# A change to a kernel

A Trainium2 kernel in Tile. Each change is traced through the code before it is run; then its result is given, and at the end why.

## The inputs

From the reference program:

~~~python
kernel_name = 'mk_adj_preln_d2_adj_256_8f8e17'
def setup_inputs(seed: int = 0):
    np.random.seed(seed)
    _w = jnp.asarray
    def _rec_inputs():
        import jax
        import jax.numpy as jnp
        _gk = jax.random.key(seed)
        x = -0.0005207 + 1.001 * jax.random.normal(jax.random.fold_in(_gk, 1), (8, 2048, 256), jnp.float32)
        _w = (1.0 + jnp.arange(2048, dtype=jnp.float32)) ** -0.5
        _w = _w / _w.mean()
        _pij = jnp.clip(0.0078125 * _w[:, None] * _w[None, :], 0.0, 1.0)
        _a = jax.random.uniform(jax.random.fold_in(_gk, 2), (2048, 2048)) < _pij
        adj = _a.astype(jnp.int32)
        return x, adj
    x, adj = _rec_inputs()
    def _L0_gnn_setup():
        import jax, jax.numpy as jnp
        import numpy as np
        import math
        CHUNK = 256
        NUM_HEADS = 4
        EPS = 1e-05
        key = jax.random.key(seed)
        ks = jax.random.split(key, 12)
        B, N, F = (4, 2048, 256)
        x = jax.random.normal(ks[0], (B, N, F), dtype=jnp.float32)
        adj_matrix = jax.random.randint(ks[1], (N, N), 0, 2, dtype=jnp.int32)
        s = 1.0 / math.sqrt(F)
        Wq = jax.random.normal(ks[2], (F, F), dtype=jnp.float32) * s
        bq = jnp.zeros((F,), dtype=jnp.float32)
        Wk = jax.random.normal(ks[3], (F, F), dtype=jnp.float32) * s
        bk = jnp.zeros((F,), dtype=jnp.float32)
        Wv = jax.random.normal(ks[4], (F, F), dtype=jnp.float32) * s
        bv = jnp.zeros((F,), dtype=jnp.float32)
        Wo = jax.random.normal(ks[5], (F, F), dtype=jnp.float32) * s
        bo = jnp.zeros((F,), dtype=jnp.float32)
        gamma = jnp.ones((F,), dtype=jnp.float32)
        beta = jnp.zeros((F,), dtype=jnp.float32)
        return {'x': x, 'adj_matrix': adj_matrix, 'Wq': Wq, 'bq': bq, 'Wk': Wk, 'bk': bk, 'Wv': Wv, 'bv': bv, 'Wo': Wo, 'bo': bo, 'gamma': gamma, 'beta': beta}
    _L0_gnn_all = _L0_gnn_setup()
    _L0_gnn_in = {k: v for k, v in _L0_gnn_all.items() if k in ('Wq', 'bq', 'Wk', 'bk', 'Wv', 'bv', 'Wo', 'bo', 'gamma', 'beta', )}
    del _L0_gnn_all
    def _L1_gnn_setup():
        import jax, jax.numpy as jnp
        import numpy as np
        IN_F = 256
        OUT_F = 256
        ALPHA = 0.01
        NEG_INF = -1000000000.0
        key = jax.random.key(seed)
        k_inp, k_adj, k_W, k_a = jax.random.split(key, 4)
        inp = jax.random.normal(k_inp, (8, 2048, IN_F), dtype=jnp.float32)
        adj = jax.random.randint(k_adj, (2048, 2048), 0, 2, dtype=jnp.int32)
        gain = 1.414
        lim_W = gain * np.sqrt(6.0 / (IN_F + OUT_F))
        W = jax.random.uniform(k_W, (IN_F, OUT_F), minval=-lim_W, maxval=lim_W, dtype=jnp.float32)
        lim_a = gain * np.sqrt(6.0 / (2 * OUT_F + 1))
        a = jax.random.uniform(k_a, (2 * OUT_F, 1), minval=-lim_a, maxval=lim_a, dtype=jnp.float32)
        return {'inp': inp, 'adj': adj, 'W': W, 'a': a}
    _L1_gnn_all = _L1_gnn_setup()
    _L1_gnn_in = {k: v for k, v in _L1_gnn_all.items() if k in ('W', 'a', )}
    del _L1_gnn_all
    return {
        "x": x,
        "adj": adj,
        "L0_gnn_Wq": _L0_gnn_in["Wq"],
        "L0_gnn_bq": _L0_gnn_in["bq"],
        "L0_gnn_Wk": _L0_gnn_in["Wk"],
        "L0_gnn_bk": _L0_gnn_in["bk"],
        "L0_gnn_Wv": _L0_gnn_in["Wv"],
        "L0_gnn_bv": _L0_gnn_in["bv"],
        "L0_gnn_Wo": _L0_gnn_in["Wo"],
        "L0_gnn_bo": _L0_gnn_in["bo"],
        "L0_gnn_gamma": _L0_gnn_in["gamma"],
        "L0_gnn_beta": _L0_gnn_in["beta"],
        "L1_gnn_W": _L1_gnn_in["W"],
        "L1_gnn_a": _L1_gnn_in["a"],
    }
~~~

## The kernel

This version passes the check below.

~~~python
from contextlib import ExitStack
import concourse.bass as bass
import concourse.tile as tile
from concourse import mybir
from concourse.masks import make_identity
from concourse._compat import with_exitstack
F32 = mybir.dt.float32
BF16 = mybir.dt.bfloat16
I32 = mybir.dt.int32
I8 = mybir.dt.int8
AF = mybir.ActivationFunctionType
ALU = mybir.AluOpType
AX = mybir.AxisListType
PSUM = bass.MemoryType.PSUM
P = 128
EPS = 1e-5
HEADS = 4
CHUNK = 256
CLIP = 10.0
SLOPE = 0.01
SHIFT = 30.0
@with_exitstack
def gnn_two_layers(
    ctx: ExitStack,
    tc: tile.TileContext,
    x: bass.AP,
    adj: bass.AP,
    wq: bass.AP,
    bq: bass.AP,
    wk: bass.AP,
    bk: bass.AP,
    wv: bass.AP,
    bv: bass.AP,
    wo: bass.AP,
    bo: bass.AP,
    gamma: bass.AP,
    beta: bass.AP,
    w1: bass.AP,
    a1: bass.AP,
    out: bass.AP,
):
    nc = tc.nc
    B, N, F = x.shape
    FC = F // P
    DH = F // HEADS
    NP = HEADS // 2
    NT = N // P
    NB = 512
    TB = NB // P
    NNB = N // NB
    NCH = N // CHUNK
    KT = CHUNK // P
    SC = float(DH) ** 0.5
    assert F == 256 and DH == 64 and N % NB == 0 and KT == 2
    const = ctx.enter_context(tc.tile_pool(name="const", bufs=1))
    xpool = ctx.enter_context(tc.tile_pool(name="xpool", bufs=2))
    small = ctx.enter_context(tc.tile_pool(name="small", bufs=4))
    ps = ctx.enter_context(tc.tile_pool(name="ps", bufs=2, space=PSUM))
    def ps_s():
        return ps.tile([P, 2, 512], F32, tag="s", name="ps_s")
    def ps_n():
        return ps.tile([P, 512], F32, tag="n", name="ps_n")
    def ps_t():
        return ps.tile([P, 512], F32, tag="t", name="ps_t")
    turn_about = [False, 0]
    def ps_m():
        if turn_about[0]:
            turn_about[1] += 1
            if turn_about[1] % 2:
                return ps_n()
        return ps_t()
    nc.scalar.preload_act_table_set("natural_log_exp_and_others")
    work = ctx.enter_context(tc.tile_pool(name="work", bufs=2, reuse_waits="tile"))
    ident = const.tile([P, P], F32, name="ident")
    make_identity(nc, ident)
    ident_b = const.tile([P, P], BF16, name="ident_b")
    nc.vector.tensor_copy(ident_b, ident)
    neghalf = const.tile([P, TB], F32, name="neghalf")
    nc.gpsimd.memset(neghalf, -0.5)
    negshift = const.tile([P, 1], F32, name="negshift")
    nc.gpsimd.memset(negshift, -SHIFT)
    ones = const.tile([P, DH], F32, name="ones")
    nc.gpsimd.memset(ones, 1.0)
    wqT = const.tile([P, FC, F], F32, name="wqT")
    wkT = const.tile([P, FC, F], F32, name="wkT")
    wvT = const.tile([P, FC, F], F32, name="wvT")
    woT = const.tile([P, FC, F], F32, name="woT")
    w1s = const.tile([P, FC, F + 2], F32, name="w1s")
    bounds = [const.tile([P, NT, NB], I8, name=f"bound{nb}") for nb in range(NNB)]
    lone = const.tile([P, NT], F32, name="lone")
    missing = const.tile([P, NT, 2], F32, name="missing")
    g = const.tile([P, NT, F + 1], F32, name="g")
    nc.gpsimd.memset(g[:, :, F:F + 1], 1.0)
    def row(src):
        return bass.AP(tensor=src.tensor, offset=src.offset, ap=[[0, P], [1, F]])
    def row_bcast(src, name):
        t = const.tile([P, F], F32, name=name)
        nc.sync.dma_start(t, row(src))
        return t
    def column(src, name):
        t = const.tile([P, FC], F32, name=name)
        nc.sync.dma_start(t, src.rearrange("(c p) -> p c", p=P))
        return t
    def load_x(b, nb, tag, bufs):
        t = xpool.tile([P, TB, F], F32, tag=tag, name=tag, bufs=bufs)
        nc.sync.dma_start(t, x[b, nb * NB:(nb + 1) * NB, :].rearrange("(t p) f -> p t f", p=P))
        return t
    def hn_tile(name="hn"):
        return work.tile([P, 2, F], F32, tag="hn", name=name, bufs=5)
    def first(piece):
        piece.first = True
        return piece
    def load_weight(w):
        raw = hn_tile("raw")
        nc.sync.dma_start(raw, w.rearrange("(c p) f -> p c f", p=P))
        return raw
    def turn_weight(raw, wT):
        pt = ps_m()
        for di in range(FC):
            for do in range(FC):
                k = di * FC + do
                nc.tensor.transpose(pt[:, k * P:(k + 1) * P], raw[:, do, di * P:(di + 1) * P], ident)
        nc.vector.tensor_copy(wT.rearrange("p c f -> p (c f)"), pt)
    HALF = N // 2
    def load_rows(t, half):
        rows = xpool.tile([P, HALF], I32, tag="x", name="rows", bufs=NNB)
        nc.sync.dma_start(rows, adj[t * P:(t + 1) * P, half * HALF:(half + 1) * HALF])
        return rows
    def missing_of(rows, t, half):
        z = work.tile([P, HALF], BF16, tag="hn", name="z", bufs=5)
        nc.vector.tensor_scalar(
            z, rows, 0.0, 0.0, op0=ALU.is_equal, op1=ALU.add, accum_out=missing[:, t, half:half + 1]
        )
        return z
    def turn_missing(z):
        pt = ps.tile([P, 8, P], BF16, tag="t", name="ps_z")
        for k in range(8):
            nc.tensor.transpose(pt[:, k, :], z[:, k * P:(k + 1) * P], ident_b)
        return pt
    def keep_bounds(pt, t, half):
        nc.scalar.activation(
            bounds[t // TB][:, half * 8:(half + 1) * 8, (t % TB) * P:(t % TB + 1) * P], pt, AF.Copy,
            scale=-2.0 * CLIP * SC, bias=CLIP * SC,
        )
    def find_lone():
        nc.vector.tensor_reduce(lone, missing, AX.X, ALU.add)
        nc.vector.tensor_scalar(lone, lone, float(N), None, op0=ALU.is_equal)
    def adjacency(t0):
        got = {}
        parts = [(t0 + i, half) for i in range(TB) for half in range(2)]
        def load(i):
            got[i] = load_rows(*parts[i])
        def find(i):
            got[i] = missing_of(got[i], *parts[i])
        def turn(i):
            got[i] = turn_missing(got[i])
        def keep(i):
            keep_bounds(got.pop(i), *parts[i])
        todo = {}
        for i in range(len(parts)):
            for at, piece in ((2 * i - 4, load), (2 * i, find), (2 * i, turn)):
                todo.setdefault(at, []).append(lambda piece=piece, i=i: piece(i))
            todo.setdefault(2 * i + 1, []).append(first(lambda i=i: keep(i)))
        return todo
    def norm_stats(t4, mv, tiles):
        for t in tiles:
            stats = small.tile([P, 6], F32, tag="stats", name="stats")
            nc.vector.bn_stats(stats, t4[:, t, :])
            nc.vector.bn_aggr(mv[:, t, :], stats)
    def norm_power(mv, rn):
        ve = small.tile([P, TB], F32, tag="ve", name="ve", bufs=2)
        nc.vector.tensor_scalar_add(ve, mv[:, :, 1], EPS)
        nc.gpsimd.tensor_tensor(rn[:, 0, :], ve, neghalf, op=ALU.pow)
    def norm_shift(mv, rn):
        nc.vector.scalar_tensor_tensor(
            rn[:, 1, :], mv[:, :, 0], -1.0, rn[:, 0, :], op0=ALU.mult, op1=ALU.mult
        )
    def norm_tiles(tag, bufs):
        mv = small.tile([P, TB, 2], F32, tag="mv", name="mv")
        rn = small.tile([P, 2, TB], F32, tag=tag, name=tag, bufs=bufs)
        return mv, rn
    def normed(t4, rn, t2):
        hn = hn_tile()
        for i in range(2):
            t = 2 * t2 + i
            nc.scalar.activation(
                hn[:, i, :], t4[:, t, :], AF.Relu, bias=rn[:, 1, t:t + 1], scale=rn[:, 0, t:t + 1]
            )
        return hn
    def transposed(hns, c):
        pt = ps_m()
        for t in range(TB):
            nc.tensor.transpose(pt[:, t * P:(t + 1) * P], hns[t // 2][:, t % 2, c * P:(c + 1) * P], ident)
        return pt
    class Projection:
        def __init__(self, b):
            self.b = b
            self.q = self.k = self.v = None
            self.x, self.mv, self.rn, self.hns, self.hT = {}, {}, {}, {}, {}
        def load(self, nb):
            self.x[nb] = load_x(self.b, nb, "xp", 2)
        def stats(self, nb, tiles):
            if tiles[0] == 0:
                self.mv[nb], self.rn[nb] = norm_tiles("krn", 2 * NNB)
            norm_stats(self.x[nb], self.mv[nb], tiles)
            if tiles[-1] == TB - 1:
                norm_power(self.mv[nb], self.rn[nb])
        def shift(self, nb):
            norm_shift(self.mv[nb], self.rn[nb])
        def norm(self, nb, t2):
            self.hns.setdefault(nb, []).append(normed(self.x[nb], self.rn[nb], t2))
        def turn(self, nb, c):
            if c == 0:
                self.hT[nb] = work.tile([P, FC, NB], F32, tag="hT", name="hT")
            pt = transposed(self.hns[nb], c)
            if c == 0:
                nc.vector.tensor_copy(self.hT[nb][:, 0, :], pt)
            else:
                nc.scalar.activation(self.hT[nb][:, 1, :], pt, AF.Copy)
        def tiles(self):
            self.q = [work.tile([P, N], F32, tag=f"q{i}", name=f"q{i}", bufs=1) for i in range(NP)]
            self.k = [work.tile([P, N], F32, tag=f"k{i}", name=f"k{i}", bufs=1) for i in range(NP)]
        def qk(self, nb):
            cols = slice(nb * NB, (nb + 1) * NB)
            for w, b_c, dst in ((wqT, bq_c, self.q), (wkT, bk_c, self.k)):
                for do in range(FC):
                    pp = ps_m()
                    for di in range(FC):
                        nc.tensor.matmul(
                            pp, w[:, di, do * P:(do + 1) * P], self.hT[nb][:, di, :],
                            start=di == 0, stop=di == FC - 1,
                        )
                    nc.scalar.activation(dst[do][:, cols], pp, AF.Identity, bias=b_c[:, do:do + 1])
        def values(self, nb):
            if self.v is None:
                self.v = work.tile([P, NT, F], F32, tag="v", name="v", bufs=1)
            for t2 in range(TB // 2):
                pp = ps_m()
                for i in range(2):
                    t = 2 * t2 + i
                    for di in range(FC):
                        nc.tensor.matmul(
                            pp[:, i * F:(i + 1) * F], self.hT[nb][:, di, t * P:(t + 1) * P], wvT[:, di, :],
                            start=di == 0, stop=di == FC - 1,
                        )
                t0 = nb * TB + 2 * t2
                nc.vector.tensor_tensor(
                    self.v[:, t0:t0 + 2, :], pp.rearrange("p (i f) -> p i f", i=2),
                    bv_r[:, None, :].to_broadcast([P, 2, F]), op=ALU.add,
                )
    SYNC = mybir.DependencyInfo(mybir.DependencyClass.Sync, mybir.DependencyReason.DATA)
    def fence(before, after):
        nop = nc.sync.nop()
        for x in before:
            tc.add_manual_dep(nop.ins, x.ins.name, SYNC, reason="both write one bank of PSUM")
        for x in after:
            tc.add_manual_dep(x.ins, nop.ins.name, SYNC, reason="both write one bank of PSUM")
    class Attention:
        STEPS = [(nb, p, j) for nb in range(NNB) for p in range(NP) for j in range(NCH)]
        def __init__(self, proj):
            self.q, self.k, self.v = proj.q, proj.k, proj.v
            self.s, self.e, self.both, self.num, self.total, self.rz, self.ctxT = ({} for _ in range(7))
        def logits(self, n, i, kt):
            nb, p, j = self.STEPS[n]
            rows = slice(i * DH, (i + 1) * DH)
            for c in range(2):
                at = (j * KT + kt) * P + c * DH
                nc.tensor.matmul(
                    self.s[n][i][c * DH:(c + 1) * DH, kt, :], self.k[p][rows, at:at + DH],
                    self.q[p][rows, nb * NB:(nb + 1) * NB], start=True, stop=True,
                )
        def values(self, n, half, kt, start=False, stop=False):
            nb, p, j = self.STEPS[n]
            rows = slice(half * DH, (half + 1) * DH)
            made = []
            for i in range(2):
                h = 2 * p + i
                made.append(nc.tensor.matmul(
                    self.num[n][i * DH:(i + 1) * DH, :], self.v[rows, j * KT + kt, h * DH:(h + 1) * DH],
                    self.e[n][rows, i * KT + kt, :], start=start, stop=stop,
                ))
            return made
        def sums(self, n, half, start=False, stop=False):
            rows = slice(half * DH, (half + 1) * DH)
            return [
                nc.tensor.matmul(
                    self.total[n][i * DH:(i + 1) * DH, :], ones[rows, :], self.both[n][rows, i, :],
                    start=start, stop=stop,
                )
                for i in range(2)
            ]
        def products(self, n, m):
            if n is not None:
                self.s[n] = [ps_s() for _ in range(2)]
            if m is not None:
                self.num[m] = ps_n()
            if n is not None and m is not None:
                self.logits(n, 0, 0)
                self.values(m, 1, 0, start=True)
                self.logits(n, 0, 1)
                upper = self.values(m, 1, 1)
                self.total[m] = ps_t()
                lower_sums = self.sums(m, 0, start=True)
                self.logits(n, 1, 0)
                lower = self.values(m, 0, 0)
                self.logits(n, 1, 1)
                self.values(m, 0, 1, stop=True)
                upper_sums = self.sums(m, 1, stop=True)
                fence(upper, lower)
                fence(lower_sums, upper_sums)
            elif n is not None:
                for kt in range(KT):
                    for i in range(2):
                        self.logits(n, i, kt)
            elif m is not None:
                nb, p, j = self.STEPS[m]
                for kt in range(KT):
                    for i in range(2):
                        h = 2 * p + i
                        nc.tensor.matmul(
                            self.num[m][i * DH:(i + 1) * DH, :],
                            self.v[:, j * KT + kt, h * DH:(h + 1) * DH], self.e[m][:, i * KT + kt, :],
                            start=kt == 0, stop=kt == KT - 1,
                        )
                self.total[m] = ps_t()
                for i in range(2):
                    nc.tensor.matmul(
                        self.total[m][i * DH:(i + 1) * DH, :], ones, self.both[m][:, i, :],
                        start=True, stop=True,
                    )
        def exponentials(self, n, i):
            nb, p, j = self.STEPS[n]
            if i == 0:
                self.e[n] = work.tile([P, 2 * KT, NB], F32, tag="e", name="e", bufs=3)
            e = self.e[n][:, i * KT:(i + 1) * KT, :]
            nc.vector.scalar_tensor_tensor(
                e, self.s[n][i], -CLIP * SC, bounds[nb][:, j * KT:(j + 1) * KT, :], op0=ALU.max, op1=ALU.min
            )
            nc.scalar.activation(e, e, AF.Exp, scale=1.0 / SC)
        def add(self, n):
            self.both[n] = work.tile([P, 2, NB], F32, tag="both", name="both")
            e = self.e[n].rearrange("p (i k) q -> p k i q", k=KT)
            nc.gpsimd.tensor_tensor(self.both[n], e[:, 0], e[:, 1], op=ALU.add)
        def invert(self, n):
            rz = self.rz[n] = work.tile([P, NB], F32, tag="rz", name="rz", bufs=3)
            nc.scalar.activation(rz, self.total.pop(n), AF.Ln)
            nc.scalar.activation(rz, rz, AF.Exp, scale=-1.0)
            del self.e[n], self.both[n]
        def scale(self, n):
            nb, p, j = self.STEPS[n]
            num, rz = self.num.pop(n), self.rz[n]
            if (p, j) == (0, 0):
                self.ctxT[nb] = work.tile([P, NP, NB], F32, tag="ctx", name="ctxT")
            dst = self.ctxT[nb][:, p, :] if j == 0 else rz
            nc.vector.tensor_tensor(dst, num, rz, op=ALU.mult)
        def gather(self, n):
            nb, p, j = self.STEPS[n]
            rz = self.rz.pop(n)
            if j > 0:
                dst = self.ctxT[nb][:, p, :]
                nc.gpsimd.tensor_tensor(dst, dst, rz, op=ALU.add)
        def period(self, n):
            steps = len(self.STEPS)
            front = n if n < steps else None
            back = n - 2 if 0 <= n - 2 < steps else None
            close = n - 3 if 0 <= n - 3 < steps else None
            self.products(front, back)
            if close is not None:
                self.scale(close)
            if front is not None:
                self.exponentials(front, 0)
            if 0 <= n - 1 < steps:
                self.add(n - 1)
            if back is not None:
                self.invert(back)
            if front is not None:
                self.exponentials(front, 1)
            if close is not None:
                self.gather(close)
    class Between:
        def __init__(self, nb, proj, attention, sd, sums):
            self.nb, self.proj, self.attention, self.sd, self.sums = nb, proj, attention, sd, sums
            self.hn0, self.pp, self.hns = {}, {}, []
        def load(self):
            self.x4 = load_x(self.proj.b, self.nb, "x", NNB)
        def residual(self, t2):
            self.hn0[t2] = normed(self.x4, self.proj.rn[self.nb], t2)
        def output(self, t2):
            ctxT = self.attention.ctxT[self.nb]
            pp = self.pp[t2] = ps_m()
            for i in range(2):
                t = 2 * t2 + i
                for c in range(FC):
                    nc.tensor.matmul(
                        pp[:, i * F:(i + 1) * F], ctxT[:, c, t * P:(t + 1) * P], woT[:, c, :],
                        start=c == 0, stop=c == FC - 1,
                    )
        def take(self, t2):
            if t2 == 0:
                self.o4 = work.tile([P, TB, F], F32, tag="o4", name="o4", bufs=1)
                self.mv, self.rn = norm_tiles("rn", 4)
            nc.vector.tensor_tensor(
                self.o4[:, 2 * t2:2 * t2 + 2, :], self.pp[t2].rearrange("p (i f) -> p i f", i=2),
                self.hn0[t2], op=ALU.add,
            )
        def bias(self):
            nc.vector.tensor_tensor(
                self.o4, self.o4, bo_r[:, None, :].to_broadcast([P, TB, F]), op=ALU.add
            )
        def stats(self, tiles):
            norm_stats(self.o4, self.mv, tiles)
            if tiles[-1] == TB - 1:
                norm_power(self.mv, self.rn)
        def shift(self):
            norm_shift(self.mv, self.rn)
        def scaled(self):
            for t in range(TB):
                o = self.o4[:, t, :]
                nc.scalar.activation(
                    o, o, AF.Identity, bias=self.rn[:, 1, t:t + 1], scale=self.rn[:, 0, t:t + 1]
                )
        def gamma(self):
            nc.vector.tensor_tensor(
                self.o4, self.o4, gamma_r[:, None, :].to_broadcast([P, TB, F]), op=ALU.mult
            )
        def beta(self):
            nc.vector.tensor_tensor(
                self.x4, self.x4, beta_r[:, None, :].to_broadcast([P, TB, F]), op=ALU.add
            )
        def add(self):
            nc.gpsimd.tensor_tensor(self.x4, self.x4, self.o4, op=ALU.add)
        def stats1(self, tiles):
            if tiles[0] == 0:
                self.mv1, self.rn1 = norm_tiles("rn", 4)
            norm_stats(self.x4, self.mv1, tiles)
            if tiles[-1] == TB - 1:
                norm_power(self.mv1, self.rn1)
        def shift1(self):
            norm_shift(self.mv1, self.rn1)
        def norm1(self, t2):
            self.hns.append(normed(self.x4, self.rn1, t2))
        def turn1(self, c):
            self.pt = transposed(self.hns, c)
        def keep1(self, c):
            if c == 0:
                self.hT = work.tile([P, FC, NB], F32, tag="hT", name="hT")
            nc.scalar.activation(
                self.hT[:, c, :], self.pt, AF.Copy, accum_out=self.sums[:, self.nb, c:c + 1]
            )
        def values(self, t):
            pp = self.pp[t] = ps_m()
            for di in range(FC):
                nc.tensor.matmul(
                    pp[:, 0:F + 2], self.hT[:, di, t * P:(t + 1) * P], w1s[:, di, :],
                    start=di == 0, stop=di == FC - 1,
                )
        def keep(self, t):
            pp = self.pp[t]
            at = self.nb * TB + t
            nc.scalar.activation(g[:, at, 0:F], pp[:, 0:F], AF.Copy)
            nc.vector.tensor_copy(self.sd[:, :, at], pp[:, F:F + 2])
        def beside(self):
            return {
                0: [self.load],
                3: [lambda: self.residual(0), lambda: self.output(0)],
                4: [first(lambda: self.take(0)), lambda: self.residual(1), lambda: self.output(1)],
                5: [first(lambda: self.take(1))],
                6: [self.bias],
                7: [lambda: self.stats(range(0, 2))],
                8: [lambda: self.stats(range(2, 4))],
                9: [self.shift, self.scaled, self.beta],
                10: [self.gamma, self.add],
                11: [lambda: self.stats1(range(0, 2))],
                12: [lambda: self.stats1(range(2, 4))],
                13: [self.shift1, lambda: self.norm1(0), lambda: self.norm1(1)],
                14: [lambda: self.turn1(0)],
                15: [first(lambda: self.keep1(0)), lambda: self.turn1(1)],
                16: [first(lambda: self.keep1(1)), lambda: self.values(0)],
                17: [first(lambda: self.keep(0)), lambda: self.values(1)],
                18: [first(lambda: self.keep(1)), lambda: self.values(2)],
                19: [first(lambda: self.keep(2)), lambda: self.values(3)],
                20: [first(lambda: self.keep(3))],
            }
    class Layer1:
        def __init__(self, b, xs, sd, sums):
            self.b, self.xs, self.sd, self.sums = b, xs, sd, sums
            self.src = {}
        def mean(self):
            hsum = small.tile([P, FC], F32, tag="hsum", name="hsum", bufs=1)
            nc.vector.tensor_reduce(hsum, self.sums.rearrange("p n c -> p c n"), AX.X, ALU.add)
            pm = ps_m()[:, 0:F]
            for c in range(FC):
                nc.tensor.matmul(
                    pm, hsum[:, c:c + 1].to_broadcast([P, P]), w1s[:, c, 0:F], start=c == 0, stop=c == FC - 1
                )
            self.average = work.tile([P, F], F32, tag="mean", name="mean", bufs=1)
            nc.scalar.activation(self.average, pm, AF.Relu, scale=1.0 / N)
        def targets(self):
            self.cd = small.tile([P, 2, NT], F32, tag="cd", name="cd", bufs=2)
            nc.scalar.activation(self.cd[:, 0, :], self.sd[:, 1, :], AF.Exp)
            nc.scalar.activation(self.cd[:, 1, :], self.sd[:, 1, :], AF.Exp, scale=SLOPE, bias=negshift)
        def sources(self, nb):
            pt = ps_m() if nb < 2 or nb % 2 else ps_s()[:, 0, :]
            for i in range(TB):
                t = TB * nb + i
                nc.tensor.transpose(
                    pt[:, i * P:(i + 1) * P], self.sd[:, 0, t:t + 1].to_broadcast([P, P]), ident
                )
            self.src[nb] = work.tile([P, NB], F32, tag="hn", name="src", bufs=5)
            nc.scalar.activation(self.src[nb], pt, AF.Exp, scale=1.0 - SLOPE, bias=negshift)
        def weights(self, nb, j4):
            w = work.tile([P, 4, NB], F32, tag="e", name="w", bufs=3)
            for i in range(4):
                j = 4 * j4 + i
                nc.vector.tensor_scalar(
                    w[:, i, :], self.src[nb], self.cd[:, 0, j:j + 1], self.cd[:, 1, j:j + 1],
                    op0=ALU.mult, op1=ALU.max,
                )
                if i % 2:
                    two = w[:, i - 1:i + 1, :]
                    nc.vector.scalar_tensor_tensor(
                        two, bounds[nb][:, j - 1:j + 1, :], 0.0, two, op0=ALU.is_gt, op1=ALU.mult
                    )
            return w
        def accumulators(self, nb):
            if nb % 2 == 0:
                return [a[:, i, :] for a in (ps_s(), ps_s()) for i in range(2)]
            return [ps_n(), ps_t(), ps_n(), ps_t()]
        def products(self, accs, w, j4):
            for i in range(4):
                j = 4 * j4 + i
                for t in range(TB):
                    nc.tensor.matmul(
                        accs[t][:, 0:F + 1], w[:, i, t * P:(t + 1) * P], g[:, j, :],
                        start=j == 0, stop=j == NT - 1,
                    )
        def finish(self, nb, accs):
            x4 = self.xs[nb]
            for t in range(TB):
                acc = accs[t]
                rz = small.tile([P, 1], F32, tag="rz1", name="rz1")
                nc.vector.tensor_scalar(rz, acc[:, F:F + 1], 1e-37, None, op0=ALU.max)
                nc.vector.reciprocal(rz, rz)
                r = work.tile([P, F], F32, tag="r", name="r")
                nc.scalar.activation(r, acc[:, 0:F], AF.Relu, scale=rz)
                nc.vector.scalar_tensor_tensor(
                    r, self.average, lone[:, nb * TB + t:nb * TB + t + 1], r, op0=ALU.mult, op1=ALU.add
                )
                nc.gpsimd.tensor_tensor(x4[:, t, :], x4[:, t, :], r, op=ALU.add)
        def store(self, nb):
            nc.sync.dma_start(
                out[self.b, nb * NB:(nb + 1) * NB, :].rearrange("(t p) f -> p t f", p=P), self.xs[nb]
            )
    E = mybir.EngineType
    ctx.enter_context(tc.manual_schedule(engines={E.PE, E.DVE, E.Activation, E.Pool, E.SP}))
    STEPS = len(Attention.STEPS)
    PER = STEPS // NNB
    proj = Projection(0)
    turn_about[0] = True
    raws = {}
    proj.load(0)
    for name, w in (("q", wq), ("k", wk), ("v", wv)):
        raws[name] = load_weight(w)
    bq_c = column(bq, "bq_c")
    bk_c = column(bk, "bk_c")
    bv_r = row_bcast(bv, "bv_r")
    proj.load(1)
    nearest = [(t, half) for t in range(TB) for half in range(2)]
    rows = {i: load_rows(*nearest[i]) for i in range(4)}
    proj.stats(0, range(TB))
    for name, wT in (("q", wqT), ("k", wkT), ("v", wvT)):
        turn_weight(raws[name], wT)
    proj.shift(0)
    proj.norm(0, 0)
    proj.norm(0, 1)
    proj.turn(0, 0)
    proj.turn(0, 1)
    proj.tiles()
    bo_r = row_bcast(bo, "bo_r")
    gamma_r = row_bcast(gamma, "gamma_r")
    beta_r = row_bcast(beta, "beta_r")
    for nb in range(NNB):
        if nb + 1 < NNB:
            proj.stats(nb + 1, range(TB))
            proj.shift(nb + 1)
            proj.norm(nb + 1, 0)
            proj.norm(nb + 1, 1)
        for i in (2 * nb, 2 * nb + 1):
            pt = turn_missing(missing_of(rows.pop(i), *nearest[i]))
            keep_bounds(pt, *nearest[i])
            if i + 4 < len(nearest):
                rows[i + 4] = load_rows(*nearest[i + 4])
        proj.qk(nb)
        if nb + 1 < NNB:
            proj.turn(nb + 1, 0)
            proj.turn(nb + 1, 1)
        if nb + 2 < NNB:
            proj.load(nb + 2)
        proj.values(nb)
    def layer1_weight():
        nc.sync.dma_start(w1s[:, :, 0:F], w1.rearrange("(c p) f -> p c f", p=P))
    def layer1_vector(i):
        a_r = work.tile([P, F], F32, tag="r", name="a_r")
        nc.sync.dma_start(a_r, row(a1[i * F:(i + 1) * F, 0]))
        prod = hn_tile("prod")
        for c in range(FC):
            nc.vector.scalar_tensor_tensor(
                prod[:, c, :], w1s[:, c, 0:F], 1.0, a_r, op0=ALU.mult, op1=ALU.mult,
                accum_out=w1s[:, c, F + i:F + i + 1],
            )
    once = {
        1: [lambda: raws.update(o=load_weight(wo)), layer1_weight],
        4: [lambda: turn_weight(raws["o"], woT)],
        5: [lambda: layer1_vector(0)],
        6: [lambda: layer1_vector(1)],
        NNB * PER - PER: [find_lone],
    }
    for nb in range(1, NNB):
        for at, pieces in adjacency(nb * TB).items():
            once.setdefault(max((nb - 1) * PER + at, 0), []).extend(pieces)
    for piece in once.pop(0):
        piece()
    stored = []
    att = Attention(proj)
    att.period(0)
    att.period(1)
    for b in range(B):
        sd = small.tile([P, 2, NT], F32, tag="sd", name="sd", bufs=2)
        sums = small.tile([P, NNB, FC], F32, tag="sums", name="sums", bufs=2)
        blocks = [Between(nb, proj, att, sd, sums) for nb in range(NNB)]
        last = blocks[NNB - 1]
        ahead = Projection(b + 1) if b + 1 < B else None
        todo = {}
        def at(n, *pieces):
            todo.setdefault(n, []).extend(pieces)
        at(5, *stored)
        for nb in range(NNB - 1):
            for n, pieces in blocks[nb].beside().items():
                at((nb + 1) * PER + n, *pieces)
        if b == 0:
            for n, pieces in once.items():
                at(n, *pieces)
        at(STEPS - 6, last.load)
        at(STEPS, lambda: last.residual(0), lambda: last.residual(1))
        if ahead:
            for nb in range(NNB):
                start = 2 + PER * nb - (nb > 0)
                if nb == 0:
                    ahead.load(0)
                else:
                    at(start - 8, lambda nb=nb: ahead.load(nb))
                at(start, lambda nb=nb: ahead.stats(nb, range(0, 2)))
                at(start + 1, lambda nb=nb: ahead.stats(nb, range(2, 4)))
                at(start + 2, lambda nb=nb: ahead.shift(nb))
            at(STEPS - 11, lambda: ahead.load(0))
            at(STEPS - 10, lambda: ahead.load(1))
            at(STEPS - 5, lambda: ahead.norm(0, 0))
            at(STEPS - 4, lambda: ahead.norm(0, 1))
            at(STEPS - 3, lambda: ahead.turn(0, 0))
            at(STEPS - 2, lambda: ahead.turn(0, 1))
            at(STEPS, ahead.tiles, lambda: ahead.norm(1, 0), lambda: ahead.norm(1, 1), lambda: ahead.qk(0))
        turn_about[0] = False
        for n in sorted(todo):
            if n < 2:
                for piece in todo.pop(n):
                    piece()
        for n in range(2, STEPS + 2):
            pieces = todo.pop(n, [])
            for piece in pieces:
                if hasattr(piece, "first"):
                    piece()
            att.period(n)
            for piece in pieces:
                if not hasattr(piece, "first"):
                    piece()
        late = [piece for n in sorted(todo) for piece in todo[n]]
        def some(k):
            for _ in range(min(k, len(late))):
                late.pop(0)()
        turn_about[0] = True
        att.period(STEPS + 2)
        some(2)
        last.output(0)
        last.output(1)
        last.take(0)
        last.take(1)
        last.bias()
        last.stats(range(TB))
        some(2)
        if ahead:
            ahead.load(2)
            ahead.turn(1, 0)
            ahead.turn(1, 1)
            ahead.values(0)
        last.shift()
        last.scaled()
        last.gamma()
        last.beta()
        last.add()
        some(len(late))
        if ahead:
            ahead.norm(2, 0)
            ahead.norm(2, 1)
            ahead.load(3)
            ahead.qk(1)
        last.stats1(range(TB))
        last.shift1()
        if ahead:
            ahead.turn(2, 0)
            ahead.turn(2, 1)
            ahead.values(1)
        last.norm1(0)
        last.norm1(1)
        if ahead:
            ahead.norm(3, 0)
            ahead.norm(3, 1)
            ahead.qk(2)
        last.turn1(0)
        last.keep1(0)
        last.turn1(1)
        last.keep1(1)
        if ahead:
            ahead.values(2)
            ahead.turn(3, 0)
            ahead.turn(3, 1)
        for t in range(TB):
            last.values(t)
            last.keep(t)
        one = Layer1(b, [blk.x4 for blk in blocks], sd, sums)
        if ahead:
            ahead.qk(3)
        one.targets()
        one.sources(0)
        one.sources(1)
        if ahead:
            ahead.values(3)
        one.mean()
        pieces = [(nb, j4) for nb in range(NNB) for j4 in range(NT // 4)]
        ws, accs = {0: one.weights(0, 0)}, {}
        for i, (nb, j4) in enumerate(pieces):
            if i + 1 < len(pieces):
                ws[i + 1] = one.weights(*pieces[i + 1])
            if j4 == 0:
                accs[nb] = one.accumulators(nb)
            if j4 == 1 and nb + 1 < NNB and nb + 1 not in one.src:
                one.sources(nb + 1)
            one.products(accs[nb], ws.pop(i), j4)
            if j4 == 0 and nb > 0:
                one.finish(nb - 1, accs.pop(nb - 1))
            if j4 == 1 and nb > 0:
                one.store(nb - 1)
            if ahead and i == len(pieces) - 3:
                proj = ahead
                att = Attention(proj)
                att.period(0)
            if ahead and i == len(pieces) - 2:
                att.period(1)
        one.finish(NNB - 1, accs.pop(NNB - 1))
        stored = [lambda one=one: one.store(NNB - 1)]
        if not ahead:
            stored.pop()()
_INS = [
    "x", "adj", "L0_gnn_Wq", "L0_gnn_bq", "L0_gnn_Wk", "L0_gnn_bk", "L0_gnn_Wv", "L0_gnn_bv",
    "L0_gnn_Wo", "L0_gnn_bo", "L0_gnn_gamma", "L0_gnn_beta", "L1_gnn_W", "L1_gnn_a",
]
def kernel(**inputs):
    import numpy as _np
    import concourse.bacc as _bacc
    import concourse.tile as _tile
    from concourse import mybir as _mybir
    from concourse.bass_utils import run_bass_kernel_spmd as _run
    nc = _bacc.Bacc("TRN2", target_bir_lowering=False, num_devices=1)
    arrays, args = {}, []
    for name in _INS:
        a = _np.ascontiguousarray(inputs[name])
        arrays[f"in_{name}_dram"] = a
        args.append(nc.dram_tensor(f"in_{name}_dram", a.shape, _mybir.dt.from_np(a.dtype), kind="ExternalInput").ap())
    shape = tuple(arrays["in_x_dram"].shape)
    args.append(nc.dram_tensor("out_0_dram", shape, F32, kind="ExternalOutput").ap())
    with _tile.TileContext(nc) as tc:
        gnn_two_layers(tc, *args)
    r = _run(nc, [arrays], core_ids=[0])
    return r.results[0]["out_0_dram"]
~~~

## The check

Each version is built for the chip and then run in the instruction-level simulator with its race detector on. The run must end, and the outputs must be finite and agree with the reference within bounds. A version can fail by a data race, a semaphore race, a deadlock, NaN or inf, wrong values, a read of memory that it has not written, or a refusal by the build. The simulator fills memory that was never written with NaN and refuses most reads of bytes that still belong to an earlier tile. Tile gives a tile its slot at its first write; tiles of one tag take their slots in the order in which the code first writes them, while other ready work may be reordered; a deadlock over slots is found when the kernel is built.

## Change 1, to the kernel above

~~~diff
--- before.py
+++ after.py
@@ -156,11 +156,13 @@
             got[i] = turn_missing(got[i])
         def keep(i):
             keep_bounds(got.pop(i), *parts[i])
+        finds = [-2, -1, 0, 4, 5, 9, 9, 11]
+        turns = [0, 1, 2, 5, 7, 10, 11, 13]
         todo = {}
-        for i in range(len(parts)):
-            for at, piece in ((2 * i - 4, load), (2 * i, find), (2 * i, turn)):
+        for i, (f, t) in enumerate(zip(finds, turns)):
+            for at, piece in ((f - 4, load), (f, find), (t, turn)):
                 todo.setdefault(at, []).append(lambda piece=piece, i=i: piece(i))
-            todo.setdefault(2 * i + 1, []).append(first(lambda i=i: keep(i)))
+            todo.setdefault(t + 1, []).append(first(lambda i=i: keep(i)))
         return todo
     def norm_stats(t4, mv, tiles):
         for t in tiles:
@@ -220,10 +222,10 @@
         def tiles(self):
             self.q = [work.tile([P, N], F32, tag=f"q{i}", name=f"q{i}", bufs=1) for i in range(NP)]
             self.k = [work.tile([P, N], F32, tag=f"k{i}", name=f"k{i}", bufs=1) for i in range(NP)]
-        def qk(self, nb):
+        def qk(self, nb, part=None):
             cols = slice(nb * NB, (nb + 1) * NB)
-            for w, b_c, dst in ((wqT, bq_c, self.q), (wkT, bk_c, self.k)):
-                for do in range(FC):
+            for i, (w, b_c, dst) in enumerate(((wqT, bq_c, self.q), (wkT, bk_c, self.k))):
+                for do in range(FC) if part in (None, i) else ():
                     pp = ps_m()
                     for di in range(FC):
                         nc.tensor.matmul(
@@ -428,7 +430,7 @@
                 self.x4, self.x4, beta_r[:, None, :].to_broadcast([P, TB, F]), op=ALU.add
             )
         def add(self):
-            nc.gpsimd.tensor_tensor(self.x4, self.x4, self.o4, op=ALU.add)
+            nc.vector.tensor_tensor(self.x4, self.x4, self.o4, op=ALU.add)
         def stats1(self, tiles):
             if tiles[0] == 0:
                 self.mv1, self.rn1 = norm_tiles("rn", 4)
@@ -461,30 +463,34 @@
             nc.vector.tensor_copy(self.sd[:, :, at], pp[:, F:F + 2])
         def beside(self):
             return {
-                0: [self.load],
-                3: [lambda: self.residual(0), lambda: self.output(0)],
-                4: [first(lambda: self.take(0)), lambda: self.residual(1), lambda: self.output(1)],
+                -1: [self.load],
+                1: [lambda: self.residual(0)],
+                2: [lambda: self.residual(1)],
+                3: [lambda: self.output(0), self.beta],
+                4: [first(lambda: self.take(0)), lambda: self.output(1)],
                 5: [first(lambda: self.take(1))],
                 6: [self.bias],
                 7: [lambda: self.stats(range(0, 2))],
                 8: [lambda: self.stats(range(2, 4))],
-                9: [self.shift, self.scaled, self.beta],
-                10: [self.gamma, self.add],
-                11: [lambda: self.stats1(range(0, 2))],
-                12: [lambda: self.stats1(range(2, 4))],
-                13: [self.shift1, lambda: self.norm1(0), lambda: self.norm1(1)],
-                14: [lambda: self.turn1(0)],
-                15: [first(lambda: self.keep1(0)), lambda: self.turn1(1)],
-                16: [first(lambda: self.keep1(1)), lambda: self.values(0)],
-                17: [first(lambda: self.keep(0)), lambda: self.values(1)],
-                18: [first(lambda: self.keep(1)), lambda: self.values(2)],
-                19: [first(lambda: self.keep(2)), lambda: self.values(3)],
-                20: [first(lambda: self.keep(3))],
+                9: [self.shift, self.scaled],
+                10: [self.gamma],
+                11: [self.add],
+                12: [lambda: self.stats1(range(0, 2))],
+                13: [lambda: self.stats1(range(2, 4))],
+                14: [self.shift1, lambda: self.norm1(0), lambda: self.norm1(1)],
+                15: [lambda: self.turn1(0)],
+                16: [first(lambda: self.keep1(0)), lambda: self.turn1(1)],
+                17: [first(lambda: self.keep1(1)), lambda: self.values(0)],
+                18: [first(lambda: self.keep(0)), lambda: self.values(1)],
+                19: [first(lambda: self.keep(1)), lambda: self.values(2)],
+                20: [first(lambda: self.keep(2)), lambda: self.values(3)],
+                21: [first(lambda: self.keep(3))],
             }
     class Layer1:
-        def __init__(self, b, xs, sd, sums):
-            self.b, self.xs, self.sd, self.sums = b, xs, sd, sums
+        def __init__(self, b, blocks, sd, sums):
+            self.b, self.blocks, self.sd, self.sums = b, blocks, sd, sums
             self.src = {}
+            self.cd = small.tile([P, 2, NT], F32, tag="cd", name="cd", bufs=2)
         def mean(self):
             hsum = small.tile([P, FC], F32, tag="hsum", name="hsum", bufs=1)
             nc.vector.tensor_reduce(hsum, self.sums.rearrange("p n c -> p c n"), AX.X, ALU.add)
@@ -495,10 +501,10 @@
                 )
             self.average = work.tile([P, F], F32, tag="mean", name="mean", bufs=1)
             nc.scalar.activation(self.average, pm, AF.Relu, scale=1.0 / N)
-        def targets(self):
-            self.cd = small.tile([P, 2, NT], F32, tag="cd", name="cd", bufs=2)
-            nc.scalar.activation(self.cd[:, 0, :], self.sd[:, 1, :], AF.Exp)
-            nc.scalar.activation(self.cd[:, 1, :], self.sd[:, 1, :], AF.Exp, scale=SLOPE, bias=negshift)
+        def targets(self, t0=0, t1=NT):
+            d = self.sd[:, 1, t0:t1]
+            nc.scalar.activation(self.cd[:, 0, t0:t1], d, AF.Exp)
+            nc.scalar.activation(self.cd[:, 1, t0:t1], d, AF.Exp, scale=SLOPE, bias=negshift)
         def sources(self, nb):
             pt = ps_m() if nb < 2 or nb % 2 else ps_s()[:, 0, :]
             for i in range(TB):
@@ -527,15 +533,17 @@
                 return [a[:, i, :] for a in (ps_s(), ps_s()) for i in range(2)]
             return [ps_n(), ps_t(), ps_n(), ps_t()]
         def products(self, accs, w, j4):
-            for i in range(4):
+            pairs = [(i, t) for i in range(4) for t in range(TB)]
+            if 4 * j4 + 4 == NT:
+                pairs = [(i, t) for t in range(TB) for i in range(4)]
+            for i, t in pairs:
                 j = 4 * j4 + i
-                for t in range(TB):
-                    nc.tensor.matmul(
-                        accs[t][:, 0:F + 1], w[:, i, t * P:(t + 1) * P], g[:, j, :],
-                        start=j == 0, stop=j == NT - 1,
-                    )
-        def finish(self, nb, accs):
-            x4 = self.xs[nb]
+                nc.tensor.matmul(
+                    accs[t][:, 0:F + 1], w[:, i, t * P:(t + 1) * P], g[:, j, :],
+                    start=j == 0, stop=j == NT - 1,
+                )
+        def finish(self, nb, accs, store=False):
+            x4 = self.blocks[nb].x4
             for t in range(TB):
                 acc = accs[t]
                 rz = small.tile([P, 1], F32, tag="rz1", name="rz1")
@@ -547,9 +555,12 @@
                     r, self.average, lone[:, nb * TB + t:nb * TB + t + 1], r, op0=ALU.mult, op1=ALU.add
                 )
                 nc.gpsimd.tensor_tensor(x4[:, t, :], x4[:, t, :], r, op=ALU.add)
+                if store:
+                    at = (nb * TB + t) * P
+                    nc.sync.dma_start(out[self.b, at:at + P, :], x4[:, t, :])
         def store(self, nb):
             nc.sync.dma_start(
-                out[self.b, nb * NB:(nb + 1) * NB, :].rearrange("(t p) f -> p t f", p=P), self.xs[nb]
+                out[self.b, nb * NB:(nb + 1) * NB, :].rearrange("(t p) f -> p t f", p=P), self.blocks[nb].x4
             )
     E = mybir.EngineType
     ctx.enter_context(tc.manual_schedule(engines={E.PE, E.DVE, E.Activation, E.Pool, E.SP}))
@@ -579,6 +590,7 @@
     bo_r = row_bcast(bo, "bo_r")
     gamma_r = row_bcast(gamma, "gamma_r")
     beta_r = row_bcast(beta, "beta_r")
+    found = {i: missing_of(rows.pop(i), *nearest[i]) for i in range(2)}
     for nb in range(NNB):
         if nb + 1 < NNB:
             proj.stats(nb + 1, range(TB))
@@ -586,12 +598,13 @@
             proj.norm(nb + 1, 0)
             proj.norm(nb + 1, 1)
         for i in (2 * nb, 2 * nb + 1):
-            pt = turn_missing(missing_of(rows.pop(i), *nearest[i]))
-            keep_bounds(pt, *nearest[i])
+            keep_bounds(turn_missing(found.pop(i)), *nearest[i])
             if i + 4 < len(nearest):
                 rows[i + 4] = load_rows(*nearest[i + 4])
         proj.qk(nb)
         if nb + 1 < NNB:
+            for i in (2 * nb + 2, 2 * nb + 3):
+                found[i] = missing_of(rows.pop(i), *nearest[i])
             proj.turn(nb + 1, 0)
             proj.turn(nb + 1, 1)
         if nb + 2 < NNB:
@@ -616,7 +629,7 @@
         NNB * PER - PER: [find_lone],
     }
     for nb in range(1, NNB):
-        for at, pieces in adjacency(nb * TB).items():
+        for at, pieces in sorted(adjacency(nb * TB).items()):
             once.setdefault(max((nb - 1) * PER + at, 0), []).extend(pieces)
     for piece in once.pop(0):
         piece()
@@ -640,8 +653,9 @@
         if b == 0:
             for n, pieces in once.items():
                 at(n, *pieces)
-        at(STEPS - 6, last.load)
-        at(STEPS, lambda: last.residual(0), lambda: last.residual(1))
+        at(STEPS - 8, last.load)
+        at(STEPS - 5, lambda: last.residual(0))
+        at(STEPS - 4, lambda: last.residual(1))
         if ahead:
             for nb in range(NNB):
                 start = 2 + PER * nb - (nb > 0)
@@ -652,13 +666,14 @@
                 at(start, lambda nb=nb: ahead.stats(nb, range(0, 2)))
                 at(start + 1, lambda nb=nb: ahead.stats(nb, range(2, 4)))
                 at(start + 2, lambda nb=nb: ahead.shift(nb))
-            at(STEPS - 11, lambda: ahead.load(0))
-            at(STEPS - 10, lambda: ahead.load(1))
-            at(STEPS - 5, lambda: ahead.norm(0, 0))
-            at(STEPS - 4, lambda: ahead.norm(0, 1))
-            at(STEPS - 3, lambda: ahead.turn(0, 0))
-            at(STEPS - 2, lambda: ahead.turn(0, 1))
-            at(STEPS, ahead.tiles, lambda: ahead.norm(1, 0), lambda: ahead.norm(1, 1), lambda: ahead.qk(0))
+            at(STEPS - 13, lambda: ahead.load(0))
+            at(STEPS - 12, lambda: ahead.load(1))
+            at(STEPS - 9, lambda: ahead.norm(0, 0))
+            at(STEPS - 8, lambda: ahead.norm(0, 1))
+            at(STEPS - 7, lambda: ahead.turn(0, 0))
+            at(STEPS - 6, lambda: ahead.turn(0, 1))
+            at(STEPS - 1, lambda: ahead.norm(1, 0))
+            at(STEPS, ahead.tiles, lambda: ahead.qk(0), lambda: ahead.norm(1, 1))
         turn_about[0] = False
         for n in sorted(todo):
             if n < 2:
@@ -673,80 +688,99 @@
             for piece in pieces:
                 if not hasattr(piece, "first"):
                     piece()
-        late = [piece for n in sorted(todo) for piece in todo[n]]
-        def some(k):
-            for _ in range(min(k, len(late))):
-                late.pop(0)()
         turn_about[0] = True
         att.period(STEPS + 2)
-        some(2)
-        last.output(0)
-        last.output(1)
-        last.take(0)
-        last.take(1)
-        last.bias()
-        last.stats(range(TB))
-        some(2)
+        for n in sorted(todo):
+            for piece in todo[n]:
+                piece()
+        one = Layer1(b, blocks, sd, sums)
+        pieces = [(nb, j4) for nb in range(NNB) for j4 in range(NT // 4)]
+        ws, accs = {}, {}
+        def early(i):
+            if i == 0:
+                accs[0] = one.accumulators(0)
+            ws[i] = one.weights(*pieces[i])
+            one.products(accs[0], ws.pop(i), i)
         if ahead:
             ahead.load(2)
             ahead.turn(1, 0)
             ahead.turn(1, 1)
             ahead.values(0)
-        last.shift()
-        last.scaled()
-        last.gamma()
+        else:
+            one.targets(0, NT - TB)
+            one.sources(0)
+        last.output(0)
+        last.output(1)
+        last.take(0)
+        last.take(1)
         last.beta()
-        last.add()
-        some(len(late))
         if ahead:
             ahead.norm(2, 0)
             ahead.norm(2, 1)
             ahead.load(3)
             ahead.qk(1)
-        last.stats1(range(TB))
-        last.shift1()
+        last.bias()
+        last.stats(range(TB))
+        last.shift()
+        last.scaled()
         if ahead:
             ahead.turn(2, 0)
             ahead.turn(2, 1)
             ahead.values(1)
-        last.norm1(0)
-        last.norm1(1)
+        else:
+            early(0)
+        last.gamma()
+        last.add()
+        last.stats1(range(TB))
+        last.shift1()
         if ahead:
             ahead.norm(3, 0)
             ahead.norm(3, 1)
             ahead.qk(2)
+        else:
+            early(1)
+        last.norm1(0)
+        last.norm1(1)
+        if ahead:
+            ahead.values(2)
+        else:
+            early(2)
         last.turn1(0)
         last.keep1(0)
         last.turn1(1)
         last.keep1(1)
         if ahead:
-            ahead.values(2)
             ahead.turn(3, 0)
             ahead.turn(3, 1)
         for t in range(TB):
             last.values(t)
             last.keep(t)
-        one = Layer1(b, [blk.x4 for blk in blocks], sd, sums)
         if ahead:
-            ahead.qk(3)
-        one.targets()
-        one.sources(0)
-        one.sources(1)
-        if ahead:
+            ahead.qk(3, 0)
+            one.targets()
+            one.sources(0)
+            one.sources(1)
+            ahead.qk(3, 1)
+            ws[0] = one.weights(0, 0)
+            one.mean()
             ahead.values(3)
-        one.mean()
-        pieces = [(nb, j4) for nb in range(NNB) for j4 in range(NT // 4)]
-        ws, accs = {0: one.weights(0, 0)}, {}
+        else:
+            one.targets(NT - TB, NT)
+            one.sources(1)
+            ws[3] = one.weights(0, 3)
+            one.mean()
         for i, (nb, j4) in enumerate(pieces):
+            if not ahead and i < 3:
+                continue
             if i + 1 < len(pieces):
                 ws[i + 1] = one.weights(*pieces[i + 1])
-            if j4 == 0:
+            if nb not in accs:
                 accs[nb] = one.accumulators(nb)
             if j4 == 1 and nb + 1 < NNB and nb + 1 not in one.src:
                 one.sources(nb + 1)
             one.products(accs[nb], ws.pop(i), j4)
             if j4 == 0 and nb > 0:
-                one.finish(nb - 1, accs.pop(nb - 1))
+                one.finish(nb - 1, accs[nb - 1])
             if j4 == 1 and nb > 0:
                 one.store(nb - 1)
             if ahead and i == len(pieces) - 3:
@@ -755,10 +789,8 @@
                 att.period(0)
             if ahead and i == len(pieces) - 2:
                 att.period(1)
-        one.finish(NNB - 1, accs.pop(NNB - 1))
+        one.finish(NNB - 1, accs[NNB - 1], store=not ahead)
         stored = [lambda one=one: one.store(NNB - 1)]
-        if not ahead:
-            stored.pop()()
 _INS = [
     "x", "adj", "L0_gnn_Wq", "L0_gnn_bq", "L0_gnn_Wk", "L0_gnn_bk", "L0_gnn_Wv", "L0_gnn_bv",
     "L0_gnn_Wo", "L0_gnn_bo", "L0_gnn_gamma", "L0_gnn_beta", "L1_gnn_W", "L1_gnn_a",
~~~

### Trace

1. The hunks, in order.
- `adjacency`: new times for load, find, turn, keep; tags "x" (4 slots), "hn" (5), PSUM "t" (2).
- `qk(nb, part)`: q and k halves separable.
- `Between.add`: GpSimd to VectorE, SBUF operands.
- `beside`: load at -1, residuals at 1 and 2, `beta` at 3, the tail one step later.
- `Layer1`: `cd` made in `__init__`, ranged `targets`, last `products` reordered, per-tile store.
- Prologue: `found`, z tiles ("hn") made one block ahead.
- `sorted` on adjacency items.
- `last.load`, `last.residual` and the `ahead` pieces move earlier ("x", "xp", "hn", "hT").
- Tail rewritten; `early` for the last batch; `accs` not popped.

2. Constants: NT=16, TB=4, NNB=4, NCH=8, STEPS=64, PER=16. The five engines are under `tc.manual_schedule`, taken here as written order on each engine. A first write into a tag with k slots then needs the tile k writes earlier to have no reader written later, or a cycle can form.

3. Are `bounds` written before they are read? The last keep falls at 13+1=14, so step 14, 30, 46 for nb=1,2,3. `exponentials` first reads `bounds[nb]` at n=16·nb. The last find is 32+11=43, and `find_lone` is at 48. For nb=1 the times ≤0 clamp to 0; `sorted` gives loads 0,1,2, find0, find1, load3, find2, turn0, then load4, so each `got[i]` exists at use. Closed.

4. Tag "x", batch 0. Adjacency loads for base 0: r0,r1,r2,r3,r4 at 0, r5 and r6 at 5, r7 at 7; finds at 0,0,0,4,5,9,9,11. r4 takes r0's slot, whose find is already written. r5, r6, r7 follow r1, r2, r3, all found. Base 16: loads at 10,11,12 follow r4, r5, r6 (found 5, 9, 9). `blocks[0].load` at 15 follows r7 (found 11). From 15 one x4 is held. At 16 two rows load (finds 20, 21), after r0' (found 14) and r1' (found 15). At 21 two more load, following r2' (found 16) and, in strict rotation, x4 of block 0. x4 is held until the store. Slots come from a free pool, and the old code also wrote rows while x4 was held, so the test is the count of live tiles. Step 21: block 0's pieces, then load5, load6, find4 in sorted order (all at offset 5, appended by i: find4 (i=4), load5, load6). Live: x4, r5, r6 = 3; at 23 r7 makes 4. At 25 r5, r6 are found. At 26, 27: r0'', find7, r1''; live at most x4, r7, r0'', r1''. At 28 r2'': x4, r0'', r1'', r2'' = 4. Find0'' at 30. At 31 `blocks[1].load` comes before find1'': x4, r1'', r2'', x4 = 4. At 32 sorted offset 0 holds find2, turn0, load3, load4: live x4, x4, r3, r4 = 4. Finds at 36, 37, then load5, load6 at 37: 4 live. At 39 load7 (11-4=7): live x4(0), x4(1), r5, r6, whose finds are at 32+9=41. r7 is a fifth tile.

5. Does load7 at 39 deadlock? It is an SP DMA that waits until find5 (VectorE, step 41) frees r5. A cycle needs something before find5 to depend on an SP instruction written after load7. `fence` does `nop = nc.sync.nop()` in every `products(n, m)`, with `upper_sums` and `lower` matmuls made to depend on the nop. `att.period(40)` writes two such nops on SP after load7 of step 39. In period 40, `lower` matmuls wait on the nop, which queues behind load7. The TensorE order is then `logits(n, 1, 1)` after `lower`, and `exponentials(40, 1)` on VectorE reads `s[40][1]`, which that matmul writes. find5 is a non-first piece at step 41, behind `exponentials(40, 1)` on VectorE. The cycle: load7 waits for a slot, slot needs find5, find5 follows the step-40 `scalar_tensor_tensor`, which needs `logits(40,1,1)`, which follows `lower`, which waits on the nop, which follows load7.

6. Can another "x" tile free a slot at 39? Recount of all writes: x4(0) at 15 and x4(1) at 31 live until `one.store` after the attention loop. r5 and r6: `finds[5]=finds[6]=9`, loads at 9-4=5, so step 37, readers at 41. r7: load at step 32+7=39. No other tile of the tag is live, and none of the four is released before 41. `load_rows` uses `tag="x"`, `bufs=NNB`, and `load_x(..., "x", NNB)` the same: four slots.

7. Is the count consistent with the passing code? Old times: load 2i-4, find 2i, so at base 32 rows load at 28,30,...,42. At step 2i: by i order, find(i) is appended before load(i+2), so live rows are i+1 and i+2 = 2. Old x4 loads were at 16, 32, 48. Live: 2+2 = 4 up to 46, exactly the limit. The new times put three rows live (5, 6, 7) between offsets 7 and 9, harmless at base 0 (3 live) and base 16 (4 live), one too many at base 32. The count agrees with `bufs=NNB`.

8. Is there an earlier fault in the prologue? Tag "hn": raws q, k, v, then hn(0,0), hn(0,1), z0, z1. After `turn_weight` and `proj.turn(0, ·)` the first five have no later readers. nb=0: hn(1,0), hn(1,1) with z0, z1 = 4; after turns, z2, z3 with the two hn = 4. nb=1 repeats with hn(2,·). Rows: r0..r3 loaded, r0, r1 found, r4, r5 load in nb=0, r2, r3 found, r6, r7 load in nb=1: at most 4. `once.pop(0)`: loads 0,1,2 follow with all prologue rows found by nb=2. Closed.

9. "hn" in the loop: at base 16, z0 at 14 to 16, z1 15 to 17, z2 16 to 18, hn0 at 17 and 18 to steps 20, 21, z3 at 20: at most 4. At 30 to 32: norm1 pair (30 to 32), z0, z1, z2 = 5 at 32, with turn0 after find2 and `turn1(1)` written before; within 5.

10. PSUM "t": each period writes `total`, read by `invert` in the same period. Side pieces at base 32: 32 `turn1(1)` and turn0, both kept first at 33, fill both slots after `invert`; they are released before period 33 writes `total`. At 33 `values(0)` and turn1 likewise. Two slots suffice.

11. Remaining places. `beta` at 3 writes x4 after residuals at 1 and 2 read it; `last.beta` follows residuals at 59, 60. `early(0..2)` reads `cd[:, :, 0:12]` and `g[:, 0:12]`, written by `targets(0, 12)` and by `keep(3)` of block 2 at 48+21=69, run in the leftover loop. `products` still starts at j=0 and each accumulator has its own bank. The last batch's block 3 is stored by `store=not ahead`. `add` on VectorE has two fp32 SBUF inputs from partition 0, legal.

12. Weighing. One fault was found, and it holds in written order on every schedule: the fifth live "x" tile at step 39 of batch 0 closes a cycle through the SP fence nop. It depends on SP keeping written order, which `manual_schedule` names. A deadlock over slots is found at build, before any run-time fault. The forecast is a deadlock.

Verdict before the run: it deadlocks (chance of passing: 7 in 100).

### Result

The version deadlocked.

~~~text
DeadlockException: Deadlock detected!
Tile rows_2505 (needed by I-2506, InstDMACopy from kernel.py::127) is waiting for a slot of tag 'x' of pool 'xpool' (bufs=4); all of that tag's slots are held by rows_2408, rows_2410, x_1244, x_2059.
If the tiles on a line above must be live at the same time, raise bufs= for their tag or give some of them another tag.
  line 812, in kernel: with _tile.TileContext(nc) as tc:
~~~

## Trying a fix

Steps 4 to 6 found this: `rows_2505` is row load 7 at step 39; `rows_2408` and `rows_2410` are loads 5 and 6, `x_1244` and `x_2059` the `x4` of blocks 0 and 1. A repair must write load 7 after find 5 or 6.

~~~diff
--- before.py
+++ after.py
@@ -161,5 +161,5 @@
         todo = {}
         for i, (f, t) in enumerate(zip(finds, turns)):
-            for at, piece in ((f - 4, load), (f, find), (t, turn)):
+            for at, piece in ((f - 4 if i < 7 else f - 2, load), (f, find), (t, turn)):
                 todo.setdefault(at, []).append(lambda piece=piece, i=i: piece(i))
             todo.setdefault(t + 1, []).append(first(lambda i=i: keep(i)))
~~~

Load 7 moves to offset 9, where `todo` lists find 5, find 6, then load 7. At step 41 the live "x" tiles are two `x4` and one row tile. At base 16 it loads at 25 and is found at 27 before the next load, so steps 27 and 28 stay within four. Find 7 keeps its place, so "hn" and PSUM counts do not change. A fault in the rewritten tail, hidden until now, is the main risk. Chance of passing: 77 in 100.

The patched version passed the check.

The run confirms the fifth "x" tile as the cause; the patched version was not run on a chip. The patch cures the fault for the check and gives up two of load 7's four steps of lead, at each of the three bases. "A repair must write load 7 after find 5 or 6": a separate tag or more slots could also serve, space allowing. "found at 27 before the next load": load 0 of base 32 comes at 26, leaving three live.

## Why change 1 failed

The rule is the pool's: a tile's first write needs a free slot of its tag, and `load_rows` and `Between.load` share four. The cycle itself is not printed; the one through SP's `fence` nops is likely. The original kernel shared the tag too, but its loads at `2 * i - 4` and finds at `2 * i` kept two row tiles live beside two `x4`.

On a chip. The build stops while the instructions are being ordered, so no program exists and nothing reaches a chip.

On a chip. The build stops while the instructions are being ordered, so no program exists and nothing reaches a chip.

The trace in hindsight. The forecast was right; step 4 decided it. False details:
- Step 2, "needs the tile k writes earlier to have no reader written later": slots do not rotate in that way. Part 6 at step 21 is four writes behind x4 of block 0, which is held until the store, and the patched version loads it at the same step. The test is the count of live tiles, as step 4 then says.
- Step 3, "load3, find2, turn0": the order at offset 0 is turn0, find2, load3.
- Step 4, "r0,r1,r2,r3,r4 at 0": r4 loads at 5-4=1. "At 16 two rows load": at 16 and 17. "At 32 ... load3, load4": load4 is at 33, and turn0 precedes find2. At step 21, "load5, load6, find4": find4 comes before the two loads, as the bracket there says.
- Step 7, "4 up to 46": the last old row load of base 32 was at 42, so after find 6 at 44 three tiles were live.
- Step 9, "5 at 32, with turn0 after find2": turn0 precedes find2, and the peak of steps 30 to 32 is 4, at step 31.

Steps 2 and 5 assumed that `manual_schedule` keeps written order. The deadlock supports that, but the cycle through the nop is not named.

To carry over. When a change moves loads earlier or bunches them in a tag that long-lived tiles also hold, count the live tiles of that tag at every new first write against `bufs`, above all in the last repetition, where the most long-lived tiles are held. A first write beyond `bufs` only waits for a slot; it deadlocks where each release it could use depends on work ordered behind that write.
